# A change to a kernel

A Trainium2 kernel in raw Bass. Each change is traced through the code before it is run; then its result is given, and at the end why.

## The inputs

The reference program's inputs, by name, type and shape:

~~~text
L0_attn_query: float32 [1, 1024, 256]
L0_attn_w_q: float32 [256, 2048]
L0_attn_b_q: float32 [2048]
L0_attn_w_k: float32 [256, 2048]
L0_attn_b_k: float32 [2048]
L0_attn_w_v: float32 [256, 2048]
L0_attn_b_v: float32 [2048]
L0_attn_w_o: float32 [2048, 256]
L0_attn_b_o: float32 [256]
L0_ffn_gate_w: float32 [32, 256]
L0_ffn_gate_bias: float32 [32]
L0_ffn_w1: float32 [32, 256, 128]
L0_ffn_w2: float32 [32, 128, 256]
L0_ffn_w3: float32 [32, 256, 128]
L0_ffn_shared_gate: float32 [256, 256]
L0_ffn_shared_up: float32 [256, 256]
L0_ffn_shared_down: float32 [256, 256]
L0_c: float32 [1, 256]
L0_wmod: float32 [256, 1536]
L1_attn_Wqkv_w: float32 [4096, 256]
L1_attn_Wqkv_b: float32 [4096]
L1_attn_lambda_q1: float32 [128]
L1_attn_lambda_k1: float32 [128]
L1_attn_lambda_q2: float32 [128]
L1_attn_lambda_k2: float32 [128]
L1_attn_subln_w: float32 [256]
L1_attn_out_w: float32 [256, 2048]
L1_attn_out_b: float32 [256]
L1_ffn_gate_w: float32 [704, 256]
L1_ffn_up_w: float32 [704, 256]
L1_ffn_down_w: float32 [256, 704]
L1_ffn_gate_s: float32 [704]
L1_ffn_up_s: float32 [704]
L1_ffn_down_s: float32 [256]
L1_c: float32 [1, 256]
L1_wmod: float32 [256, 1536]
L2_attn_Wq: float32 [256, 256]
L2_attn_bq: float32 [256]
L2_attn_Wk: float32 [256, 256]
L2_attn_bk: float32 [256]
L2_attn_Wv: float32 [256, 256]
L2_attn_bv: float32 [256]
L2_attn_Wo: float32 [256, 256]
L2_attn_bo: float32 [256]
L2_ffn_w_gate: float32 [1024, 256]
L2_ffn_w_up: float32 [1024, 256]
L2_ffn_w_down: float32 [256, 1024]
L2_c: float32 [1, 256]
L2_wmod: float32 [256, 1536]
L3_attn_W_in: float32 [256, 256]
L3_attn_b_in: float32 [256]
L3_attn_W_gx: float32 [8, 32, 16]
L3_attn_b_gx: float32 [8, 16]
L3_attn_W_ga: float32 [8, 32, 16]
L3_attn_b_ga: float32 [8, 16]
L3_attn_a_real: float32 [128]
L3_attn_a_imag: float32 [128]
L3_attn_W_out: float32 [256, 256]
L3_attn_b_out: float32 [256]
L3_ffn_W_base: float32 [256, 256]
L3_ffn_b_base: float32 [256]
L3_ffn_router_W: float32 [8, 256]
L3_ffn_A: float32 [8, 16, 256]
L3_ffn_Bw: float32 [8, 256, 16]
L3_c: float32 [1, 256]
L3_wmod: float32 [256, 1536]
~~~

## The kernel

This version passes the check below. Parts that the changes do not touch are left out, as marked.

~~~python
from contextlib import ExitStack
import numpy as np
import concourse.bass as bass
from concourse import mybir
F32 = mybir.dt.float32
BF16 = mybir.dt.bfloat16
U32 = mybir.dt.uint32
I32 = mybir.dt.int32
ALU = mybir.AluOpType
ACT = mybir.ActivationFunctionType
AX_X = mybir.AxisListType.X
P = 128
TOKENS = 1024
TILES = TOKENS // P
# ... lines 15 to 34 left out
class Core:
    def __init__(self, nc, ctx):
# ... lines 37 to 58 left out
        self.stats = sb("stats", [P, TILES, 6], F32)
# ... lines 60 to 67 left out
        self.norm_sems = {key: self.sem("norm_" + key) for key in
                          ("stats", "mv", "veps", "rstd", "xn", "transposed", "ht_kept",
# ... lines 70 to 93 left out
class Norm:
# ... lines 95 to 99 left out
    def stats(self, dve, i):
        core, s = self.core, self.s
        dve.bn_stats(core.stats[:, i, :], core.x[:, i, :]).then_inc(s["stats"], 1)
        dve.wait_ge(s["stats"], self.count(i))
        dve.bn_aggr(core.mv[:, i, :], core.stats[:, i, :]).then_inc(s["mv"], 1)
        dve.wait_ge(s["mv"], self.count(i))
        dve.tensor_scalar(core.veps[:, i:i + 1], core.mv[:, i, 1:2], LN_EPS, None, ALU.add).then_inc(s["veps"], 1)
# ... lines 107 to 111 left out
    def scale(self, dve, i):
        core, s = self.core, self.s
        dve.wait_ge(s["rstd"], self.count(i))
        dve.tensor_scalar(core.xn[:, i, :], core.x[:, i, :], core.mv[:, i, 0:1], core.rstd[:, i:i + 1],
                          ALU.subtract, ALU.mult).then_inc(s["xn"], 1)
    def turn(self, pe, i, banks):
        core, s = self.core, self.s
        pe.wait_ge(s["xn"], self.count(i))
        if i >= 2:
            pe.wait_ge(s["ht_kept"], self.count(i - 2))
        for k in range(KT):
            last = pe.transpose(banks[i % 2][:, k * P:k * P + P], core.xn[:, i, k * P:k * P + P], core.ident[:])
        last.then_inc(s["transposed"], 1)
    def keep(self, act, i, banks):
# ... lines 126 to 130 left out
        for k in range(KT):
            last = act.activation(core.ht[:, k, i * P:i * P + P], banks[i % 2][:, k * P:k * P + P], ACT.Identity,
                                  scale=modc[:, 2 * self.which, k:k + 1], bias=modc[:, 2 * self.which + 1, k:k + 1])
# ... lines 134 to 171 left out
        before = 5 * self.layer
# ... lines 173 to 187 left out
def start(core, A):
    nc = core.nc
    norm = Norm(core, 0)
    mod = Modulation(core, 0, 4, 5)
    banks = [core.ps[:, b, :] for b in range(2)]
    with ExitStack() as ctx:
# ... lines 194 to 219 left out
        def _(dve):
            dve.wait_ge(core.s_x, 16)
            for i in range(TILES):
                norm.stats(dve, i)
                if i >= 1:
                    norm.scale(dve, i - 1)
# ... lines 226 to 228 left out
            norm.scale(dve, TILES - 1)
# ... lines 230 to 236 left out
        def _(pe):
            pe.wait_ge(s_const, 8)
            mod.products(pe)
            for i in range(TILES):
                norm.turn(pe, i, banks)
def causal_blocks(i):
    return i + 1
def attention_l0(core, A, norm):
    nc = core.nc
    HEADS, HD = 16, 128
    PAIRS = HEADS // 2
    STEPS = 2 * TILES
# ... lines 249 to 253 left out
    before = [sum(chunks[:s]) for s in range(STEPS + 2)]
# ... lines 255 to 260 left out
    index_of = {(b, what): n for n, b, what in GROUPS.values()}
    FIRST = ((0, "k0"), (0, "q0"), (0, "k1"), (0, "q1"), (0, "v0"), (0, "v1"), (1, "k0"))
    NG, NF = len(GROUPS), len(FIRST)
    with ExitStack() as ctx:
        w = carve(core.early, *2 * [(3 * KT * HD + 2,)])
        probs, probs_t, *qt = carve(core.arena, (2, TOKENS), (2, TILES, P), (TOKENS,), (TOKENS,))
        bias_v = core.sb("bias_v", [P, HEADS], F32, ctx)
# ... lines 268 to 272 left out
        att = core.sb("att", [P, HEADS, TOKENS], F32, ctx)
        wo = core.sb("wo", [P, HEADS, D], F32, ctx)
# ... lines 275 to 286 left out
        turned = core.sem("turned", ctx)
        turned_kept = core.sem("turned_kept", ctx)
        valued = core.sem("valued", ctx)
        att_kept = core.sem("att_kept", ctx)
# ... lines 291 to 295 left out
        T = [ps[:, 4, :], ps[:, 5, :]]
# ... lines 297 to 301 left out
        def _(sp):
# ... lines 303 to 313 left out
            sp.dma_start(w[1][:], A["l0_wqkv"][HEADS - 1]).then_inc(w_sem[1], 16)
            sp.wait_ge(att_kept, 4 * PAIRS + 1)
            core.load_arena(sp, A, 0)
        @block.tensor
        def _(pe):
# ... lines 319 to 336 left out
            def scores(p, s):
                b, i = (s // TILES) % 2, s % TILES
                pe.wait_ge(exped, STEPS * p + s - 2 + 1 + CREDIT)
                n = causal_blocks(i) * P
                for c in range(0, n, BANK):
                    e = min(n, c + BANK)
                    pe.matmul(S[s % 2][:, c:e], qt[b][:, i * P:i * P + P], kt[b][:, c:e], start=True, stop=(e < n))
                pe.matmul(S[s % 2][:, n - P:n], core.ident_bf[:], core.causal_bf[:], start=False,
                          stop=True).then_inc(scored, 1)
            def transposes(p, s):
                i = s % TILES
                pe.wait_ge(normed, STEPS * p + s + 1)
                for c in range(chunks[s]):
                    pe.wait_ge(turned_kept, PER_PAIR * p + before[s] + c - 2 + 1 + CREDIT)
                    tb = T[(before[s] + c) % 2]
# ... lines 352 to 354 left out
                    last.then_inc(turned, 1)
            def values(p, s):
                b, i = s // TILES, s % TILES
                if i % 4 == 0:
                    pe.wait_ge(att_kept, 4 * p + s // 4 + 1)
                for j in range(causal_blocks(i)):
                    if j % 4 == 0:
                        pe.wait_ge(turned_kept, PER_PAIR * p + before[s] + j // 4 + 1 + CREDIT)
                    last = pe.matmul(V[:, (i % 4) * P:(i % 4) * P + P], v[b][:, j, :], probs_t[:, s % 2, j, :],
                                     start=(j == 0), stop=(j == causal_blocks(i) - 1))
                last.then_inc(valued, 1)
            def pair(p, is_last):
                for s in range(2, STEPS + 2):
# ... lines 368 to 371 left out
                    if s < STEPS or not is_last:
                        scores(p, s)
# ... lines 374 to 386 left out
                    values(p, s - 2)
            pe.sem_inc(valued, CREDIT)
            pe.wait_ge(core.early_in, 16)
            for n, (b, what) in enumerate(FIRST):
                group(b, what, n)
                if n == 5:
                    pe.wait_ge(kept, 4)
                    scores(0, 0)
                    scores(0, 1)
# ... lines 396 to 400 left out
            pe.wait_ge(att_kept, 4 * PAIRS + 1)
            for i in range(TILES):
                if i >= 2:
                    pe.wait_ge(added, i - 1)
                for h in range(HEADS):
                    last = pe.matmul(S[i % 2][:, 0:D], att[:, h, i * P:i * P + P], wo[:, h, :],
                                     start=(h == 0), stop=(h == HEADS - 1))
                last.then_inc(outed, 1)
                if i >= 1:
                    norm.turn(pe, i - 1, T)
            norm.turn(pe, TILES - 1, T)
        @block.scalar
        def _(act):
            act.sem_inc(exped, CREDIT)
# ... lines 415 to 426 left out
            def exps(p, s):
                n = causal_blocks(s % TILES) * P
                act.wait_ge(maxed, STEPS * p + s + 1)
                if s >= 2:
                    act.wait_ge(turned, turned_by(p, s - 2))
                act.activation(probs[:, s % 2, 0:n], S[s % 2][:, 0:n], ACT.Exp, bias=nmax[:, s % 2:s % 2 + 1],
                               accum_out=rsum[:, s % 2:s % 2 + 1]).then_inc(exped, 1)
            def pair(p, is_last):
                for s in range(2, STEPS + 2 * (not is_last)):
                    exps(p, s)
# ... lines 437 to 440 left out
            for n, (b, what) in enumerate(FIRST):
                if what[0] != "q":
                    keep(b, what, n)
                if n == 5:
                    exps(0, 0)
                    exps(0, 1)
# ... lines 447 to 449 left out
            for i in range(TILES):
                norm.keep(act, i, T)
# ... lines 452 to 456 left out
        def _(dve):
            dve.sem_inc(turned_kept, CREDIT)
            dve.sem_inc(att_kept, 1)
# ... lines 460 to 467 left out
            def keep_att(p, s):
                dve.wait_ge(valued, STEPS * p + s + 1 + CREDIT)
                h, c = 2 * p + s // TILES, (s % TILES) // 4
                dve.tensor_scalar(att[:, bass.ds(h, 1), c * BANK:c * BANK + BANK].rearrange("p a t -> p (a t)"), V,
                                  bias_v[:, bass.ds(h, 1)], None, ALU.add).then_inc(att_kept, 1)
            def maxes(p, s):
                n = causal_blocks(s % TILES) * P
                dve.wait_ge(scored, STEPS * p + s + 1)
                dve.tensor_reduce(nmax[:, s % 2:s % 2 + 1], S[s % 2][:, 0:n], AX_X, ALU.max,
                                  negate=True).then_inc(maxed, 1)
            def scale_rows(p, s):
                n = causal_blocks(s % TILES) * P
                dve.wait_ge(exped, STEPS * p + s + 1 + CREDIT)
                dve.reciprocal(rinv[:, s % 2:s % 2 + 1], rsum[:, s % 2:s % 2 + 1]).then_inc(inverted, 1)
                dve.wait_ge(inverted, STEPS * p + s + 1)
                dve.tensor_scalar(probs[:, s % 2, 0:n], probs[:, s % 2, 0:n], rinv[:, s % 2:s % 2 + 1], None,
                                  ALU.mult).then_inc(normed, 1)
            def keep_turned(p, s):
                i = s % TILES
                for c in range(chunks[s]):
                    m = min(4, causal_blocks(i) - 4 * c)
                    dve.wait_ge(turned, PER_PAIR * p + before[s] + c + 1)
                    if c == 0:
                        dve.wait_ge(valued, STEPS * p + s - 2 + 1 + CREDIT)
                    dve.tensor_copy(probs_t[:, s % 2, 4 * c:4 * c + m, :],
                                    T[(before[s] + c) % 2][:, 0:m * P].rearrange("p (t d) -> p t d", t=m)
                                    ).then_inc(turned_kept, 1)
            def pair(p, is_last):
                for s in range(2, STEPS + 2):
                    if s < STEPS or not is_last:
                        maxes(p, s)
                    if s - 1 < STEPS or not is_last:
                        keep_turned(p, s - 1)
                    if s < STEPS or not is_last:
                        scale_rows(p, s)
                    if s in GROUPS and GROUPS[s][2][0] == "q" and not (is_last and s >= TILES):
                        keep_q(GROUPS[s][1], GROUPS[s][2], NG * p + NF + GROUPS[s][0])
                    if (s - 2) % 4 == 3:
                        keep_att(p, s - 2)
# ... lines 507 to 510 left out
            maxes(0, 0)
            scale_rows(0, 0)
            maxes(0, 1)
            keep_turned(0, 0)
            scale_rows(0, 1)
# ... lines 516 to 520 left out
def add_gated(dve, core, which, b, b_loaded, loaded, gated, gated_done, outs, outed, added, norm):
# ... lines 522 to 527 left out
    for i in range(TILES):
# ... lines 529 to 532 left out
        if norm is not None:
            dve.wait_ge(gated_done, 2 + i + 1)
            norm.stats(dve, i)
            norm.scale(dve, i)
EXPERTS, TOP, GROUPS_OF, TOP_GROUPS, GROUP = 32, 4, 4, 2, 8
# ... lines 538 to 559 left out
def route(core, A, slots_in, idx, wk, shared, picked, wexp, loaded):
    nc = core.nc
    x, xn, ht, ps = core.x, core.xn, core.ht, core.ps
    with ExitStack() as ctx:
# ... lines 564 to 566 left out
        scores = buf("scores", [P, TILES, EXPERTS])
# ... lines 568 to 597 left out
        step = core.sem("route_step", ctx)
# ... lines 599 to 679 left out
        def _(act):
            act.wait_ge(gated, 1)
            act.activation(scores[:].rearrange("p t e -> p (t e)"), logits, ACT.Sigmoid).then_inc(sigmoid_done, 1)
# ... lines 683 to 692 left out
        def _(dve):
            done = [0]
            def after(ins):
                ins.then_inc(step, 1)
                done[0] += 1
                dve.wait_ge(step, done[0])
# ... lines 699 to 705 left out
            after(dve.tensor_tensor(sc[:], scores[:], gbias[:].rearrange("p (a e) -> p a e", a=1).to_broadcast([P, TILES, EXPERTS]), ALU.add))
# ... lines 707 to 742 left out
            for i in range(TILES):
                last = dve.tensor_tensor(prod[:, i, :, :], hot[:, i, :, :], scores[:, i:i + 1, :].to_broadcast([P, TOP, EXPERTS]), ALU.mult)
# ... lines 745 to 768 left out
def experts(core, A, slots_in, slots_out, wexp, loaded):
# ... lines 770 to 773 left out
    with ExitStack() as ctx:
# ... lines 775 to 781 left out
        turned = core.sem("e_turned", ctx)
# ... lines 783 to 791 left out
        T = [ps[:, b, 0:D].rearrange("p (k t) -> p k t", k=KT) for b in range(2)]
# ... lines 793 to 804 left out
        def _(pe):
            pe.sem_inc(downed, CREDIT)
            pe.sem_inc(upped, CREDIT)
            def turn(g, r):
                q = RING * g + r
                pe.wait_ge(rows_loaded[r], 16 * (g + 1))
                pe.wait_ge(bt_kept, q - 2 + 1 + CREDIT)
                for k in range(KT):
                    last = pe.transpose(T[r % 2][:, k, :], rows[r][:, k * P:k * P + P], core.ident[:])
                last.then_inc(turned, 1)
# ... lines 815 to 833 left out
            def round_(g, is_last):
                for r in range(RING):
                    if r + 1 < RING:
                        turn(g, r + 1)
                    elif not is_last:
                        turn(g + 1, 0)
# ... lines 840 to 843 left out
            turn(0, 0)
# ... lines 845 to 848 left out
        def _(act):
            act.sem_inc(bt_kept, CREDIT)
            def keep_turned(g, r):
                q = RING * g + r
                act.wait_ge(turned, q + 1)
                act.wait_ge(upped, q - 2 + 1 + CREDIT)
                for k in range(KT):
                    last = act.activation(bt[r % 2][:, k, :], T[r % 2][:, k, :], ACT.Identity,
                                          scale=core.modc[:, 2, k:k + 1], bias=core.modc[:, 3, k:k + 1])
                last.then_inc(bt_kept, 1)
# ... lines 859 to 863 left out
            def round_(g, is_last):
                for r in range(RING):
                    if r + 1 < RING:
                        keep_turned(g, r + 1)
                    elif not is_last:
                        keep_turned(g + 1, 0)
# ... lines 870 to 875 left out
            keep_turned(0, 0)
# ... lines 877 to 880 left out
        def _(dve):
            dve.sem_inc(hid_done, CREDIT)
            dve.sem_inc(res_kept, CREDIT)
# ... lines 884 to 912 left out
def combine(core, slots_out, idx, wk, shared, picked, norm):
    nc = core.nc
    with ExitStack() as ctx:
        gathered = [core.sem(f"gathered{i}", ctx) for i in range(TILES // 2)]
        step = core.sem("c_step", ctx)
# ... lines 918 to 933 left out
        def _(pe):
            for i in range(TILES):
                norm.turn(pe, i, banks)
# ... lines 937 to 941 left out
        def _(dve):
            n = 0
            for i in range(TILES):
                if i % 2 == 0:
                    dve.wait_ge(gathered[i // 2], 2 * 16 * TOP)
                for k in range(TOP):
                    j = i * TOP + k
                    dve.scalar_tensor_tensor(out=shared[:, i, :], in0=picked[:, j, :], scalar=wk[:, j:j + 1],
                                             in1=shared[:, i, :], op0=ALU.mult, op1=ALU.add).then_inc(step, 1)
                    n += 1
                    dve.wait_ge(step, n)
                dve.tensor_tensor(shared[:, i, :], shared[:, i, :], core.gate[:, 1, :], ALU.mult).then_inc(step, 1)
                n += 1
                dve.wait_ge(step, n)
                dve.tensor_tensor(core.x[:, i, :], core.x[:, i, :], shared[:, i, :], ALU.add).then_inc(step, 1)
                n += 1
                dve.wait_ge(step, n)
                norm.stats(dve, i)
                if i >= LAG:
                    norm.scale(dve, i - LAG)
            for i in range(TILES - LAG, TILES):
                norm.scale(dve, i)
def attention_l1(core, A, norm):
    nc = core.nc
    GROUPS, HD, MAPS = 4, 128, 2
    VD = 2 * HD
    STEPS = 2 * TILES
# ... lines 969 to 972 left out
    LAST = STEPS + 2
    chunks = [(causal_blocks(s % TILES) + 3) // 4 for s in range(LAST + 1)]
# ... lines 975 to 988 left out
    for s in range(3, LAST + 1):
# ... lines 990 to 997 left out
    with ExitStack() as ctx:
# ... lines 999 to 1037 left out
        turned = core.sem("turned", ctx)
# ... lines 1039 to 1050 left out
        T = [ps[:, 4, :], ps[:, 5, :]]
# ... lines 1052 to 1064 left out
        def turn_bank(g, kind, t, c):
            return T[turn_no(0 if not isinstance(g, int) else g, kind, t, c) % 2]
        def active(t, is_last):
            return t < STEPS or not is_last
# ... lines 1069 to 1097 left out
        def _(pe):
# ... lines 1099 to 1119 left out
            def scores(g, s, m):
                b, i = (s // TILES) % 2, s % TILES
                pe.wait_ge(exped, MICRO * g + MAPS * (s - 1) + m + 1 + CREDIT)
                n = causal_blocks(i) * P
                for c in range(0, n, BANK):
                    e = min(n, c + BANK)
                    pe.matmul(S[m][:, c:e], q[b][m][:, i * P:i * P + P], k[m][:, c:e], start=True, stop=(e < n))
                pe.matmul(S[m][:, n - P:n], core.ident_bf[:], core.causal_bf[:], start=False,
                          stop=True).then_inc(scored, 1)
            def turn(g, t):
                pe.wait_ge(mixed_done, STEPS * g + t + 1 + CREDIT)
                for c in range(chunks[t]):
                    n = turn_no(g, "p", t, c)
                    to = turn_bank(g, "p", t, c)
                    pe.wait_ge(turned_kept, n - 2 + 1 + CREDIT)
                    for j in range(4 * c, min(4 * c + 4, causal_blocks(t % TILES))):
                        last = pe.transpose(to[:, (j % 4) * P:(j % 4) * P + P], mixed[:, t % 2, j * P:j * P + P],
                                            core.ident[:])
                    last.then_inc(turned, 1)
            def turn_out(g, t):
# ... lines 1140 to 1145 left out
                last.then_inc(turned, 1)
            def values(g, t):
                pe.wait_ge(o_kept, STEPS * g + t + 1)
                n = causal_blocks(t % TILES)
                for j in range(n):
                    if j % 4 == 0:
                        pe.wait_ge(turned_kept, turn_no(g, "p", t, j // 4) + 1 + CREDIT)
                    last = pe.matmul(O, mixed_t[:, t % 2, j, :], v[:, j, :], start=(j == 0), stop=(j == n - 1))
                last.then_inc(valued, 1)
            def kv_group(g, is_last):
                for s in range(3, LAST + 1):
# ... lines 1157 to 1164 left out
                    if active(s, is_last):
                        for m in range(MAPS):
                            scores(g, s, m)
                    if active(s - 1, is_last):
                        turn(g, s - 1)
# ... lines 1170 to 1184 left out
                    if active(s - 2, is_last):
                        values(g, s - 2)
# ... lines 1187 to 1189 left out
            pe.sem_inc(valued, CREDIT)
            pe.sem_inc(turned, 2)
            for n, what in enumerate(FIRST):
# ... lines 1193 to 1195 left out
                if n == 4:
                    pe.wait_ge(kept, 4)
                    for m in range(MAPS):
                        scores(0, 0, m)
            for s in (1, 2):
                for m in range(MAPS):
                    scores(0, s, m)
                turn(0, s - 1)
            pe.wait_ge(kept, NF - 1)
            values(0, 0)
# ... lines 1206 to 1210 left out
            for i in range(TILES):
# ... lines 1212 to 1217 left out
                if i >= 1:
                    norm.turn(pe, i - 1, T)
            norm.turn(pe, TILES - 1, T)
        @block.scalar
        def _(act):
            act.sem_inc(exped, CREDIT)
            act.sem_inc(o_kept, 1)
# ... lines 1225 to 1234 left out
            def exps(g, s, m):
                n = causal_blocks(s % TILES) * P
                act.wait_ge(maxed, MICRO * g + MAPS * s + m + 1)
                act.wait_ge(mixed_done, STEPS * g + s - 2 + 1 + CREDIT)
                act.activation(ex[:, s % 2, m, 0:n], S[m][:, 0:n], ACT.Exp, bias=nmax[:, s % 2, m:m + 1],
                               accum_out=rsum[:, s % 2, m:m + 1]).then_inc(exped, 1)
            def keep_o(g, t):
# ... lines 1242 to 1245 left out
                act.activation(osq[:, t % 2, :], o[:, t % 2, :], ACT.Square, scale=float(VD) ** -0.5,
                               accum_out=ssq[:, t % 2:t % 2 + 1]).then_inc(squared, 1)
            def kv_group(g, is_last):
                for s in range(3, LAST + 1):
                    if active(s, is_last):
                        for m in range(MAPS):
                            exps(g, s, m)
# ... lines 1253 to 1255 left out
                    if active(s - 2, is_last):
# ... lines 1257 to 1262 left out
            for s in range(3):
                for m in range(MAPS):
                    exps(0, s, m)
# ... lines 1266 to 1269 left out
            for i in range(TILES):
                norm.keep(act, i, T)
# ... lines 1272 to 1289 left out
        def _(dve):
            dve.sem_inc(turned_kept, CREDIT + 2)
            dve.sem_inc(mixed_done, CREDIT)
            dve.sem_inc(on_done, CREDIT)
            dve.wait_ge(lam_loaded, 32)
            for j in range(2):
                dve.tensor_tensor_reduce(out=lam_rows[:, 2 * j, :], in0=lam_rows[:, 2 * j, :], in1=lam_rows[:, 2 * j + 1, :],
                                         scale=1.0, scalar=0.0, op0=ALU.mult, op1=ALU.add,
# ... lines 1298 to 1317 left out
            def maxes(g, s):
                n = causal_blocks(s % TILES) * P
                for m in range(MAPS):
                    dve.wait_ge(scored, MICRO * g + MAPS * s + m + 1)
                    dve.tensor_reduce(nmax[:, s % 2, m:m + 1], S[m][:, 0:n], AX_X, ALU.max,
                                      negate=True).then_inc(maxed, 1)
            def turned_by(g, kind, t):
                return turn_no(g, kind, t, chunks[t] - 1 if kind == "p" else 0) + 1
            def mix(g, s):
# ... lines 1327 to 1336 left out
                if s >= 2:
                    dve.wait_ge(turned, turned_by(g, "p", s - 2))
                dve.scalar_tensor_tensor(out=mixed[:, b, 0:n], in0=ex[:, b, 0, 0:n], scalar=rinv[:, b, 0:1],
                                         in1=ex[:, b, 1, 0:n], op0=ALU.mult, op1=ALU.add).then_inc(mixed_done, 1)
            def keep_turned(g, t):
                for c in range(chunks[t]):
                    m = min(4, causal_blocks(t % TILES) - 4 * c)
                    dve.wait_ge(turned, turn_no(g, "p", t, c) + 1)
                    if c == 0:
                        dve.wait_ge(valued, STEPS * g + t - 2 + 1 + CREDIT)
                    dve.tensor_copy(mixed_t[:, t % 2, 4 * c:4 * c + m, :],
                                    turn_bank(g, "p", t, c)[:, 0:m * P].rearrange("p (t d) -> p t d", t=m)
                                    ).then_inc(turned_kept, 1)
            def scale_rows(g, t):
                dve.wait_ge(rms_done, STEPS * g + t + 1)
                dve.wait_ge(turned, turned_by(g, "o", t - 2))
                dve.tensor_scalar(on[:, t % 2, :], o[:, t % 2, :], rms[:, t % 2:t % 2 + 1], None,
                                  ALU.mult).then_inc(on_done, 1)
            def keep_out(g, t):
                dve.wait_ge(turned, turn_no(g, "o", t, 0) + 1)
# ... lines 1357 to 1361 left out
            def kv_group(g, is_last):
                for s in range(3, LAST + 1):
                    if active(s, is_last):
                        maxes(g, s)
                    scale_rows(g, s - 3)
                    if active(s - 1, is_last):
                        keep_turned(g, s - 1)
                    if active(s, is_last):
# ... lines 1370 to 1377 left out
            for s in range(3):
                maxes(0, s)
                if s > 0:
                    keep_turned(0, s - 1)
# ... lines 1382 to 1387 left out
def swiglu(core, A, hidden, scaled, run, units_before, norm):
# ... lines 1389 to 1394 left out
    with ExitStack() as ctx:
# ... lines 1396 to 1412 left out
        def _(pe):
# ... lines 1414 to 1423 left out
            def down(c):
                pe.wait_ge(s["hid_done"], units_before + NF * (c + 1))
                for j in range(4):
# ... lines 1427 to 1434 left out
                    if c == 1:
                        for t in ((0, 1), (2, 3), (4,), (5, 6))[j]:
                            norm.turn(pe, t, turn_banks)
# ... lines 1438 to 1444 left out
            norm.turn(pe, TILES - 1, turn_banks)
        @block.scalar
        def _(act):
# ... lines 1448 to 1450 left out
            for n, (c, f) in enumerate(UNITS):
# ... lines 1452 to 1455 left out
                act.activation(sil[0:m, n % 2, :], ps[0:m, 2 * (n % 2), :], ACT.Silu,
                               scale=scales[0:m, 0, f:f + 1] if scaled else 1.0).then_inc(s["silued"], 1)
# ... lines 1458 to 1464 left out
        def _(dve):
# ... lines 1466 to 1485 left out
            def add(c):
                for j in range(4):
# ... lines 1488 to 1493 left out
                    norm.stats(dve, i)
                    if c == 1:
                        norm.scale(dve, i)
# ... lines 1497 to 1500 left out
            for i in range(4):
                norm.scale(dve, i)
            add(1)
def ffn_l1(core, A, norm):
    swiglu(core, A, 704, True, 0, 0, norm)
def ffn_l2(core, A, norm):
    swiglu(core, A, 1024, False, 1, 2 * len(range(0, 704, P)), norm)
def attention_l2(core, A, norm):
    nc = core.nc
    HEADS, HD = 4, 64
    STEPS = 2 * HEADS
    ROUNDS = TILES // 2
    SCALE = 0.5
    x, ht, ps = core.x, core.ht, core.ps
    with ExitStack() as ctx:
        w, bias = carve(core.early, (3, KT, D), (3, KT))
        wo = core.sb("wo", [P, KT, D], F32, ctx)
        bo = core.sb("bo", [P, D], F32, ctx)
        qt = core.sb("qt", [P, KT, TOKENS], F32, ctx)
        kt = core.sb("kt", [P, KT, TOKENS], F32, ctx)
        v = core.sb("v", [P, TILES, D], F32, ctx)
        qc = core.sb("qc", [P, 2, KT, P], F32, ctx)
        probs = core.sb("probs", [P, 2, TOKENS], F32, ctx)
        probs_t = core.sb("probs_t", [P, 2, TILES, P], F32, ctx)
        nmax = core.sb("nmax", [P, 2], F32, ctx)
        rsum = core.sb("rsum", [P, 2], F32, ctx)
        rinv = core.sb("rinv", [P, 2], F32, ctx)
        att = core.sb("att", [P, 2, KT, P], F32, ctx)
        gated = core.sb("gated", [P, 2, D], F32, ctx)
        wo_loaded = core.sem("wo_loaded", ctx)
        projected = core.sem("projected", ctx)
        kept = core.sem("kept", ctx)
        q_copied = core.sem("q_copied", ctx)
        scored = core.sem("scored", ctx)
        maxed = core.sem("maxed", ctx)
        exped = core.sem("exped", ctx)
        inverted = core.sem("inverted", ctx)
        normed = core.sem("normed", ctx)
        turned = core.sem("turned", ctx)
        turned_kept = core.sem("turned_kept", ctx)
        valued = core.sem("valued", ctx)
        att_kept = core.sem("att_kept", ctx)
        outed = core.sem("outed", ctx)
# ... lines 1544 to 1550 stand in the diff
        O = ps[:, 7, 0:D]
        GROUPS = [(part, m, c) for m in range(KT) for c in range(CHUNKS) for part in (0, 1)] + [(2, c, 0) for c in range(4)]
        block = ctx.enter_context(nc.Block(no_gpsimd_drain=True))
        @block.sync
        def _(sp):
            sp.dma_start(wo[:], A["l2_wo"]).then_inc(wo_loaded, 16)
            sp.dma_start(bo[:], A["l2_bo"].to_broadcast([P, D])).then_inc(wo_loaded, 16)
            core.load_arena(sp, A, 2)
# ... lines 1559 to 1565 stand in the diff
                if n >= 4:
                    pe.wait_ge(kept, n - 3)
                W = ps[:, 4 + n % 4, :]
                if part < 2:
                    for k in range(KT):
                        last = pe.matmul(W, w[:, part, k, m * P:m * P + P], ht[:, k, c * BANK:c * BANK + BANK],
                                         start=(k == 0), stop=(k == KT - 1))
                else:
                    for j in range(2):
                        t = (2 * m + j) * P
                        for k in range(KT):
                            last = pe.matmul(W[:, j * D:j * D + D], ht[:, k, t:t + P], w[:, part, k, :],
                                             start=(k == 0), stop=(k == KT - 1))
                last.then_inc(projected, 1)
            pe.wait_ge(kept, len(GROUPS))
            def scores(g, u):
                h, slot = u % HEADS, (u // HEADS) % 2
                if h == 0:
                    pe.wait_ge(q_copied, 2 * g + u // HEADS + 1)
                pe.wait_ge(exped, STEPS * g + u - 2 + 1 + CREDIT)
                r = HD * (h % 2)
                for c in range(CHUNKS):
                    last = pe.matmul(S[u % 2][:, c * BANK:c * BANK + BANK], qc[r:r + HD, slot, h // 2, :],
                                     kt[r:r + HD, h // 2, c * BANK:c * BANK + BANK], start=True, stop=True)
                last.then_inc(scored, 1)
            def turn(g, u):
                pe.wait_ge(normed, STEPS * g + u + 1)
                for c in range(2):
                    pe.wait_ge(turned_kept, 2 * (STEPS * g + u) + c - 2 + 1 + CREDIT)
                    for j in range(4):
                        last = pe.transpose(T[c][:, j * P:j * P + P], probs[:, u % 2, (4 * c + j) * P:(4 * c + j + 1) * P],
                                            core.ident[:])
                    last.then_inc(turned, 1)
            def values(g, u):
                h = u % HEADS
                if h == 0:
                    pe.wait_ge(att_kept, 2 * g + u // HEADS + 1)
                r = HD * (h % 2)
                for j in range(TILES):
                    if j % 4 == 0:
                        pe.wait_ge(turned_kept, 2 * (STEPS * g + u) + j // 4 + 1 + CREDIT)
                    last = pe.matmul(V[r:r + HD, h // 2, :], v[:, j, h * HD:h * HD + HD], probs_t[:, u % 2, j, :],
                                     start=(j == 0), stop=(j == TILES - 1))
                last.then_inc(valued, 1)
            def out(g, t):
                pe.wait_ge(att_kept, 2 * g + t + 1 + 1)
                pe.wait_ge(gated_done, 2 * g + t + 1)
                for k in range(KT):
# ... lines 1614 to 1633 stand in the diff
            act.sem_inc(exped, CREDIT)
            act.wait_ge(core.early_in, 48)
            for n, (part, m, c) in enumerate(GROUPS):
                if part == 0:
                    continue
                act.wait_ge(projected, n + 1)
                act.wait_ge(kept, n)
                W = ps[:, 4 + n % 4, :]
                if part == 1:
                    act.activation(kt[:, m, c * BANK:c * BANK + BANK], W, ACT.Identity,
                                   bias=bias[:, 1, m:m + 1]).then_inc(kept, 1)
                else:
                    act.activation(v[:, 2 * m:2 * m + 2, :], W.rearrange("p (t d) -> p t d", t=2),
# ... lines 1647 to 1653 stand in the diff
                act.wait_ge(valued, STEPS * g + HEADS * (t + 1) + CREDIT)
                act.wait_ge(outed, 2 * g + t - 1 + 1)
# ... lines 1656 to 1668 stand in the diff
            round_(ROUNDS - 1, True)
            for i in range(TILES):
                norm.keep(act, i, T)
        @block.gpsimd
        def _(pool):
            for i in range(TILES):
                norm.root(pool, i)
        @block.vector
        def _(dve):
            dve.sem_inc(turned_kept, CREDIT)
            dve.sem_inc(gated_done, 1)
            dve.wait_ge(core.early_in, 48)
            for n, (part, m, c) in enumerate(GROUPS):
                if part:
                    continue
                dve.wait_ge(projected, n + 1)
                if n > 0:
                    dve.wait_ge(kept, n)
                dve.tensor_scalar(qt[:, m, c * BANK:c * BANK + BANK], ps[:, 4 + n % 4, :], bias[:, 0, m:m + 1], SCALE,
                                  ALU.add, ALU.mult).then_inc(kept, 1)
            dve.wait_ge(wo_loaded, 32)
            dve.tensor_tensor(gated[:, 0, :], core.gate[:, 0, :], bo[:], ALU.mult).then_inc(bo_done, 1)
            dve.wait_ge(bo_done, 1)
            dve.tensor_tensor(x[:], x[:], gated[:, 0:1, :].to_broadcast([P, TILES, D]), ALU.add).then_inc(bo_done, 1)
            dve.wait_ge(bo_done, 2)
            dve.wait_ge(kept, len(GROUPS))
            def copy_q(g, t):
                tile = 2 * g + t
                at = slice(tile * P, tile * P + P) if isinstance(g, int) else bass.ds(tile * P, P)
                dve.tensor_copy(qc[:, t % 2, :, :], qt[:, :, at]).then_inc(q_copied, 1)
            def maxes(g, u):
                dve.wait_ge(scored, STEPS * g + u + 1)
                dve.tensor_reduce(nmax[:, u % 2:u % 2 + 1], S[u % 2], AX_X, ALU.max, negate=True).then_inc(maxed, 1)
            def scale_rows(g, u):
                dve.wait_ge(exped, STEPS * g + u + 1 + CREDIT)
                dve.reciprocal(rinv[:, u % 2:u % 2 + 1], rsum[:, u % 2:u % 2 + 1]).then_inc(inverted, 1)
                dve.wait_ge(inverted, STEPS * g + u + 1)
                dve.tensor_scalar(probs[:, u % 2, :], probs[:, u % 2, :], rinv[:, u % 2:u % 2 + 1], None,
# ... lines 1707 to 1713 stand in the diff
                                    T[c].rearrange("p (t d) -> p t d", t=4)).then_inc(turned_kept, 1)
            def add(g, t):
                dve.wait_ge(outed, 2 * g + t + 1 + 1)
                dve.tensor_tensor(gated[:, t, :], O, core.gate[:, 0, :], ALU.mult).then_inc(gated_done, 1)
                dve.wait_ge(gated_done, 2 * g + t + 1 + 1)
# ... lines 1719 to 1755 stand in the diff
def recurrence_l3(core, A, norm):
    nc = core.nc
    x, ht, ps = core.x, core.ht, core.ps
    FRAMES = TOKENS // FRAME
    with ExitStack() as ctx:
        def buf(name, shape=(P, TOKENS), dt=F32):
            return core.sb("r_" + name, list(shape), dt, ctx)
        w_in, w_g, cols = carve(core.early, (KT, D), (2, KT, P), (6,))
        w_out = buf("w_out", (P, KT, D))
        b_out = buf("b_out", (P, D))
        xh = buf("xh", (P, KT, TOKENS))
        gx = buf("gx")
        ga = buf("ga")
        c = buf("c", (P, 16))
        r1 = buf("r1")
        r2 = buf("r2")
        th = buf("th")
        keep = buf("keep")
        phi = buf("phi")
        ends = buf("ends", (P, FRAMES))
        ends_k = buf("ends_k", (P, FRAMES))
        ends_f = buf("ends_f", (P, FRAMES))
        base = buf("base", (P, FRAMES + 1))
        ones = buf("ones", (P, FRAMES))
        f1 = buf("f1")
        f2 = buf("f2")
        k1 = buf("k1")
        k2 = buf("k2")
        sin1 = buf("sin1")
        cos1 = buf("cos1")
        sin2 = buf("sin2")
        cos2 = buf("cos2")
        zr = buf("zr")
        zi = buf("zi")
        m1 = buf("m1")
        m2 = buf("m2")
        sr = buf("sr")
        si = buf("si")
        h = buf("h", (P, KT, TOKENS))
        gated = buf("gated", (P, 2, D))
# ... lines 1796 to 1800 left out
        step = core.sem("r_step", ctx)
# ... lines 1802 to 1813 left out
        bo_done = core.sem("r_bo", ctx)
# ... lines 1815 to 1831 left out
        def _(pe):
# ... lines 1833 to 1848 left out
            for i in range(TILES):
# ... lines 1850 to 1855 left out
                if i >= 1:
                    norm.turn(pe, i - 1, turn_banks)
            norm.turn(pe, TILES - 1, turn_banks)
        @block.scalar
        def _(act):
# ... lines 1861 to 1871 left out
            act.activation(c[:, 2:3], c[:, 1:2], ACT.Exp, scale=-1.0).then_inc(a_exp, 1)
            act.wait_ge(c_ready, 2)
            act.activation(r2[:], ga[:], ACT.Exp, scale=c[:, 8:9]).then_inc(decayed, 1)
            act.activation(r1[:], ga[:], ACT.Exp, scale=c[:, 9:10]).then_inc(decayed, 1)
            for n, (dst, src) in enumerate(((cos2, f2), (sin2, f1))):
                act.wait_ge(angle, n + 1)
                act.activation(dst[:], src[:], ACT.Sin, scale=TURN).then_inc(waved, 1)
# ... lines 1879 to 1881 left out
            act.activation(sr[:], k1[:], ACT.Sqrt, scale=0.5).then_inc(rooted, 1)
            for n, (dst, src) in enumerate(((cos1, f2), (sin1, f1))):
                act.wait_ge(angle, n + 3)
                act.activation(dst[:], src[:], ACT.Sin, scale=TURN).then_inc(waved, 1)
# ... lines 1886 to 1888 left out
        def _(dve):
            done = [0]
            def after(ins):
                ins.then_inc(step, 1)
                done[0] += 1
                dve.wait_ge(step, done[0])
# ... lines 1895 to 1967 left out
            add_gated(dve, core, 0, b_out, out_loaded, 32, gated, bo_done, [ps[:, i % 4, 0:D] for i in range(TILES)],
                      outed, added, norm)
def lora_l3(core, A):
# ... lines 1971 to 1974 left out
    with ExitStack() as ctx:
# ... lines 1976 to 1987 left out
        step = core.sem("l_step", ctx)
        picked_done = core.sem("picked_done", ctx)
        turned = core.sem("l_turned", ctx)
# ... lines 1991 to 1993 left out
        bo_done = core.sem("l_bo", ctx)
# ... lines 1995 to 2001 left out
        def _(pe):
# ... lines 2003 to 2008 left out
            for i in range(TILES):
# ... lines 2010 to 2012 left out
                pe.transpose(ps[:, 3 + i % 2, 0:P], picked[:, i, :], core.ident[:]).then_inc(turned, 1)
# ... lines 2014 to 2022 left out
        def _(act):
            for i in range(TILES):
                act.wait_ge(turned, i + 1)
                act.activation(inner[:, i, :], ps[:, 3 + i % 2, 0:P], ACT.Copy).then_inc(inner_kept, 1)
        @block.vector
        def _(dve):
            done = [0]
            def after(ins):
                ins.then_inc(step, 1)
                done[0] += 1
                dve.wait_ge(step, done[0])
# ... lines 2034 to 2053 left out
            add_gated(dve, core, 1, b_base, core.arena_in, 64, gated, bo_done, [ps[:, 5 + i % 2, 0:D] for i in range(TILES)],
                      outed, added, None)
def pack(inputs):
# ... lines 2057 to 2067 left out
    out["l0_bv"] = a["L0_attn_b_v"].reshape(heads, hd).T
# ... lines 2069 to 2071 left out
    out["arena0"] = beside(rows_by_partition(a["L0_ffn_gate_w"].T), on_all(a["L0_ffn_gate_bias"]),
# ... lines 2073 to 2089 left out
    out["l1_subln"] = a["L1_attn_subln_w"].reshape(KT, P).T
    out["l1_wo"] = rows_by_partition(a["L1_attn_out_w"].T)
# ... lines 2092 to 2094 left out
    wd = np.pad(a["L1_ffn_down_w"].T, ((0, full - inter), (0, 0)))
    s = np.stack([np.pad(a[f"L1_ffn_{n}_s"], (0, full - inter)) for n in ("gate", "up")])
    out["arena1"] = beside(rows_by_partition(a["L1_ffn_gate_w"].T), rows_by_partition(a["L1_ffn_up_w"].T),
# ... lines 2098 to 2102 left out
    out["arena2"] = beside(*(rows_by_partition(a[f"L2_ffn_w_{n}"].T) for n in ("gate", "up", "down")))
# ... lines 2104 to 2114 left out
    out["arena3"] = beside(rows_by_partition(inner.T), rows_by_partition(a["L3_ffn_W_base"].T),
# ... lines 2116 to 2152 left out
~~~

## The check

Each version is built for the chip and then run in the instruction-level simulator with its race detector on. The run must end, and the outputs must be finite and agree with the reference within bounds. A version can fail by a data race, a semaphore race, a deadlock, NaN or inf, wrong values, a read of memory that it has not written, or a refusal by the build. The simulator fills memory that was never written with NaN and refuses most reads of bytes that still belong to an earlier tile. The race detector takes semaphore waits and drains, with what follows from them, as order. Queue order serves between TensorE's matmuls and transposes, except in the row-tile case below; on another engine it does not order a compute instruction's write after an earlier compute instruction's read, whatever the distance. It also counts as data races, when nothing orders them, two engines on one PSUM bank and 32-partition quadrant, reads included; two matmuls from different row tiles of one tiling mode into one bank and quadrant; and two Pool instructions in which different Q7 cores both read or both write the same 16 partitions, the cores being counted from each operand's start partition. A wait on an engine's compute instruction covers its earlier compute instructions. Most reads of SBUF or PSUM bytes last written under another tensor's name are refused, padding included.

## Change 1, to the kernel above

~~~diff
--- before.py
+++ after.py
@@ -1544,7 +1544,9 @@
         gated_done = core.sem("gated_done", ctx)
         bo_done = core.sem("bo_done", ctx)
         CREDIT = 2
-        TURN_CREDIT = 4
+        LAST = STEPS + 4
+        def active(u, is_last):
+            return u < STEPS or not is_last
         S = [ps[:, 0:2, :].rearrange("p a b -> p (a b)"), ps[:, 2:4, :].rearrange("p a b -> p (a b)")]
         T = [ps[:, 4, :], ps[:, 5, :]]
         V = ps[:, 6, 0:KT * P].rearrange("p (k q) -> p k q", k=KT)
@@ -1559,7 +1561,6 @@
         @block.tensor
         def _(pe):
             pe.sem_inc(valued, CREDIT)
-            pe.sem_inc(turned, TURN_CREDIT)
             pe.sem_inc(outed, 1)
             pe.wait_ge(core.early_in, 48)
             for n, (part, m, c) in enumerate(GROUPS):
@@ -1614,20 +1615,29 @@
                     last = pe.matmul(O, att[:, t, k, :], wo[:, k, :], start=(k == 0), stop=(k == KT - 1))
                 last.then_inc(outed, 1)
             def round_(g, is_last):
-                for u in range(1, STEPS + 1):
-                    if not (is_last and u == STEPS):
+                for u in range(HEADS, LAST):
+                    if active(u, is_last):
                         scores(g, u)
-                    turn(g, u - 1)
-                    if u == HEADS + 1:
-                        out(g, 0)
-                    values(g, u - 1)
-                out(g, 1)
-            scores(0, 0)
+                    if active(u - 1, is_last):
+                        turn(g, u - 1)
+                    if is_last and u == LAST - 2:
+                        for i in range(5):
+                            norm.turn(pe, i, T)
+                    if u == 7 or u == 11:
+                        out(g, u // 8)
+                    if active(u - 2, is_last):
+                        values(g, u - 2)
+            for u in range(HEADS):
+                scores(0, u)
+                if u >= 1:
+                    turn(0, u - 1)
+                if u >= 2:
+                    values(0, u - 2)
             pe.wait_ge(wo_loaded, 32)
             with pe.Fori(0, ROUNDS - 1) as g:
                 round_(g, False)
             round_(ROUNDS - 1, True)
-            for i in range(TILES):
+            for i in range(5, TILES):
                 norm.turn(pe, i, T)
         @block.scalar
         def _(act):
@@ -1647,7 +1657,8 @@
                                    ACT.Copy).then_inc(kept, 1)
             def exps(g, u):
                 act.wait_ge(maxed, STEPS * g + u + 1)
-                act.wait_ge(turned, 2 * (STEPS * g + u - 2) + 2 + TURN_CREDIT)
+                if u >= 2:
+                    act.wait_ge(turned, 2 * (STEPS * g + u - 2) + 2)
                 act.activation(probs[:, u % 2, :], S[u % 2], ACT.Exp, bias=nmax[:, u % 2:u % 2 + 1],
                                accum_out=rsum[:, u % 2:u % 2 + 1]).then_inc(exped, 1)
             def keep_att(g, t):
@@ -1656,13 +1667,14 @@
                 for k in range(KT):
                     last = act.activation(att[:, t, k, :], V[:, k, :], ACT.Identity, bias=bias[:, 2, k:k + 1])
                 last.then_inc(att_kept, 1)
-            exps(0, 0)
+            for u in range(HEADS):
+                exps(0, u)
             def round_(g, is_last):
-                for u in range(1, STEPS + 1):
-                    if not (is_last and u == STEPS):
+                for u in range(HEADS, LAST):
+                    if active(u, is_last):
                         exps(g, u)
-                    if u % HEADS == 0:
-                        keep_att(g, u // HEADS - 1)
+                    if u == 5 or u == 9:
+                        keep_att(g, u // 8)
             act.sem_inc(att_kept, 1)
             with act.Fori(0, ROUNDS - 1) as g:
                 round_(g, False)
@@ -1707,7 +1719,7 @@
                                   ALU.mult).then_inc(normed, 1)
             def keep_turned(g, u):
                 for c in range(2):
-                    dve.wait_ge(turned, 2 * (STEPS * g + u) + c + 1 + TURN_CREDIT)
+                    dve.wait_ge(turned, 2 * (STEPS * g + u) + c + 1)
                     if c == 0:
                         dve.wait_ge(valued, STEPS * g + u - 2 + 1 + CREDIT)
                     dve.tensor_copy(probs_t[:, u % 2, 4 * c:4 * c + 4, :],
@@ -1719,37 +1731,39 @@
                 tile = 2 * g + t
                 at = slice(tile, tile + 1) if isinstance(g, int) else bass.ds(tile, 1)
                 dve.tensor_tensor(x[:, at, :], x[:, at, :], gated[:, t:t + 1, :], ALU.add).then_inc(bo_done, 1)
+            def step(g, u, is_last):
+                if active(u, is_last):
+                    maxes(g, u)
+                if u >= 1 and active(u - 1, is_last):
+                    keep_turned(g, u - 1)
+                if active(u, is_last):
+                    scale_rows(g, u)
             def round_(g, is_last):
-                for u in range(1, STEPS + 1):
-                    if not (is_last and u == STEPS):
-                        if u == 1:
-                            copy_q(g, 1)
-                        if u == HEADS + 1 and not is_last:
-                            copy_q(g, 2)
-                        maxes(g, u)
-                    keep_turned(g, u - 1)
-                    if not (is_last and u == STEPS):
-                        scale_rows(g, u)
-                    if is_last and u <= TILES - 2:
-                        norm.stats(dve, u - 1)
-                        norm.scale(dve, u - 1)
-                    if u == HEADS + 1:
+                for u in range(HEADS, LAST):
+                    if u == 6 and not is_last:
+                        copy_q(g, 2)
+                    if u == 10 and not is_last:
+                        copy_q(g, 3)
+                    step(g, u, is_last)
+                    if u == 7:
                         add(g, 0)
-                    if is_last and u == TILES:
-                        dve.wait_ge(bo_done, 2 + TILES - 1)
-                        norm.stats(dve, TILES - 2)
-                        norm.scale(dve, TILES - 2)
+                    if is_last:
+                        if u == 10:
+                            dve.wait_ge(bo_done, 2 + TILES - 1)
+                        if u < 11:
+                            norm.stats(dve, u - HEADS)
+                            norm.scale(dve, u - HEADS)
                 add(g, 1)
-                if is_last:
-                    dve.wait_ge(bo_done, 2 + TILES)
-                    norm.stats(dve, TILES - 1)
-                    norm.scale(dve, TILES - 1)
             copy_q(0, 0)
-            maxes(0, 0)
-            scale_rows(0, 0)
+            copy_q(0, 1)
+            for u in range(HEADS):
+                step(0, u, False)
             with dve.Fori(0, ROUNDS - 1) as g:
                 round_(g, False)
             round_(ROUNDS - 1, True)
+            dve.wait_ge(bo_done, 2 + TILES)
+            norm.stats(dve, TILES - 1)
+            norm.scale(dve, TILES - 1)
 ROUND = 1.5 * 2.0 ** 23
 TURN = 6.283185
 FRAME = 64
~~~

### Trace

1. The diff, in order.
 - Constants: `TURN_CREDIT` goes; `LAST = STEPS + 4` and `active` arrive.
 - PE start: `pe.sem_inc(turned, TURN_CREDIT)` is removed.
 - PE rounds: `u` runs over `range(HEADS, LAST)`, with values trailing scores by two. A prologue runs `u` = 0 to 3 with `scores`, `turn`, `values`. Five `norm.turn` calls move into the last round.
 - ACT `exps`: the wait on `turned` loses its credit and is skipped for u < 2.
 - ACT rounds: the prologue is `exps(0, 0..3)`; `keep_att` moves to u = 5 and 9.
 - DVE `keep_turned`: the wait on `turned` loses the credit.
 - DVE rounds: a `step` helper, `copy_q` at u = 6 and 10, `add(g, 0)` at u = 7, and moved norm statistics.

2. Numbers. TILES is 8, HEADS is 4, so STEPS = 8, ROUNDS = 4, LAST = 12. A round runs u = 4 to 11; u = 8 to 11 are the next round's steps 0 to 3. `active(u, True)` is false from 8 on, so round 3 only drains there.

3. `turned` without credit. Each `turn` increments it twice. `keep_turned(0, 0)` waits for 1 and then 2. `exps(0, 2)` waits `2 * (8*0 + 2 - 2) + 2` = 2, that is, the transposes that read `probs[:, 0, :]`. `exps(0, 3)` waits 4. The values left without a wait, u = 0 and 1, are the first writers of their slots. The removed increment and the removed addends agree.

4. Query copies. Before the prologue `copy_q(0, 0)` and `copy_q(0, 1)` bring `q_copied` to 2; `scores(0, 4)` waits 2. `copy_q(g, 2)` at u = 6 gives 2g + 3, which `scores(g, 8)` wants. Does it overwrite slot 0 of `qc` under a matmul? The DVE has already passed `dve.wait_ge(scored, STEPS * g + u + 1)` for u = 5, which covers scores 0 to 3 of that tile. `copy_q(g, 3)` at u = 10 follows the wait for u = 9, covering 4 to 7, and makes 2g + 4, the value for u = 4 of round g + 1. The largest tile is 2*2 + 3 = 7, in range.

5. Score banks. `scores(g, u)` waits `exped` at 8g + u + 1. With the credit of 2 that means exp number u - 2 has finished, and that exp itself waited for the maximum. `S[u % 2]` is thus free on both readers.

6. The prologue on the PE, run by hand. u = 0: `scores(0, 0)`. u = 1: `scores(0, 1)`, then `turn(0, 0)`, which needs `normed` at 1. u = 2: `scores(0, 2)`, needing `exped` at 3, then `turn(0, 1)`, needing `normed` at 2, then `values(0, 0)`. u = 3 would give `scores(0, 3)`, `turn(0, 2)`, `values(0, 1)`.

7. What does `values(0, 0)` wait for? Its head is 0, so `pe.wait_ge(att_kept, 2 * g + u // HEADS + 1)` asks for 1. The writers of `att_kept` are two: `last.then_inc(att_kept, 1)` in `keep_att`, first called at u = 5 of a round, and `act.sem_inc(att_kept, 1)`. The DVE start credits only `turned_kept` and `gated_done`; the PE start credits only `valued` and `outed`. The sync block touches `wo_loaded`, and the ACT start credits `exped`.

8. Where does that credit stand? On the ACT queue it comes after `for u in range(HEADS): exps(0, u)`, just before the `Fori`. Earlier it followed only `exps(0, 0)`; now all four exps precede it.

9. Can ACT finish `exps(0, 3)` while the PE stands at `values(0, 0)`? `exps(0, 2)` needs `maxed` at 3 and `turned` at 2; scores 2 and `turn(0, 0)` are already issued, so it goes through. `exps(0, 3)` begins with `act.wait_ge(maxed, STEPS * g + u + 1)` = 4.

10. The fourth maximum is `maxes(0, 3)` in the DVE's `step(0, 3, False)`, behind `dve.wait_ge(scored, 4)`. Before it, steps 0 to 2 give three maxima, and `keep_turned(0, 0)` and `keep_turned(0, 1)` draw on turns 0 and 1, both issued. So the DVE reaches this wait.

11. The fourth `scored` is `scores(0, 3)`, at PE prologue trip u = 3, after `values(0, 0)` at trip 2. The PE is still at its wait for `att_kept`. The Trainium skill describes each engine as its own instruction stream synchronized through semaphores, so nothing later on the PE stream can feed `scored` past that blocking wait.

12. The ring is complete: PE `values(0, 0)` waits for `att_kept` 1; ACT gives it only after `exps(0, 3)`; that waits for `maxed` 4; DVE gives it only after `scored` 4; PE gives that only after `values(0, 0)`. No timing enters: all four are program order and fixed counts. Could a stale nonzero `att_kept` rescue it? The credit exists because the count starts at 0, and the next waits of 2g + t + 2 in `out` count from that same base.

13. Remaining places, briefly. `out(g, 0)` at u = 7 follows `values(g, 3)` and uses `att_kept` from `keep_att(g, 0)` at ACT u = 5; `out(g, 1)` at u = 11 pairs with u = 9. `add(g, 0)` at DVE u = 7 comes after step 7, and `out(g, 0)` needs nothing later from the DVE. `values(g, 8)` at PE u = 10 waits `att_kept` 2g + 3, given by `keep_att(g, 1)` at ACT u = 9, whose `valued` target is `values(g, 7)` at PE u = 9. Steady state looks consistent.

14. Last round. `norm.turn` for tiles 0 to 4 comes at u = 10, after `turn(3, 7)` at u = 8, in the same T banks. In `Norm.turn` only i >= 2 waits, on `ht_kept`. Whether `values(3, 7)` at u = 9, through its `turned_kept` wait, covers the DVE's reads of T: it waits for both chunks of step 7, so yes. ACT `norm.keep` follows its last round. None of this is reached.

15. Weighing. The only fault found is the ring of steps 7 to 12, met in the prologue of `attention_l2` on every schedule. The forecast is that the run stops there with PE, ACT and DVE waiting on one another, before any wrong value or race in the new order can appear.

Verdict before the run: it deadlocks (chance of passing: 3 in 100).

### Result

The version deadlocked.

~~~text
DeadlockException: Deadlock detected!
simulate(): machine quiescent with 14 timeline(s) still parked — deadlock:
  Core 0: PE waits for ACT, ACT waits for DVE, DVE waits for PE.
  The program has branches, so an instruction said to be still to come may never run.
  Core 0: PE is stuck at I-7315 (EventSemaphore, just before kernel.py:1608): att_kept_2 (Sem219) is 0 and must be >= 1. ACT I-7880 (EventSemaphore, just after kernel.py:1662) would add 1, but comes 2 instructions after I-7878, where ACT is stuck; 4 more instructions would add 
~~~

## Trying a fix

Step 12 found it: the message's PE stuck at I-7315 is `values(0, 0)`, with `att_kept_2` 0 of 1; ACT I-7880 is the credit, two instructions past I-7878 in `exps(0, 3)`. The message is cut. The credit must precede the prologue exps.

~~~diff
--- before.py
+++ after.py
@@ -1668,4 +1668,5 @@
                     last = act.activation(att[:, t, k, :], V[:, k, :], ACT.Identity, bias=bias[:, 2, k:k + 1])
                 last.then_inc(att_kept, 1)
+            act.sem_inc(att_kept, 1)
             for u in range(HEADS):
                 exps(0, u)
@@ -1676,5 +1677,4 @@
                     if u == 5 or u == 9:
                         keep_att(g, u // 8)
-            act.sem_inc(att_kept, 1)
             with act.Fori(0, ROUNDS - 1) as g:
                 round_(g, False)
~~~

With the credit ahead of `exps(0, 0)`, `values(0, 0)` passes and `scores(0, 3)` can feed `maxes(0, 3)` and `exps(0, 3)`. The total stays one, so `values(g, 4)` still needs `keep_att(g, 0)` for 2g + 2. The hidden risk is the part never reached: the shared T banks and `norm.turn` in the last round, and the reuse of `qc`. Their waits, followed by hand, hold, so a pass is likely. Chance of passing: 88 in 100.

The patched version passed the check.

The run confirms that one moved credit ends the deadlock and that the rest of the change passes; the patched version was not run on a chip. The patch cures the fault and gives up nothing of the change. The first lines of `Norm.keep` and the body of `Norm.count` are not printed, so for the `norm.turn` calls the try's claim that the waits hold rests in part on the run. One sentence of the try is too strong: "The credit must precede the prologue exps." The credit has to precede only `exps(0, 3)`, since `exps(0, 2)` needs nothing behind `values(0, 0)`.

## Why change 1 failed

An initial credit has to stand on its engine's stream before any work that depends on what the credited wait holds back. In the kernel before the change the credit followed only `exps(0, 0)`, which of the PE's work needs only the opening credit on `turned` and `scores(0, 0)`, both issued before any `values`.

The rule comes from the code's fixed counts and from the Trainium skill's architecture page: engines synchronize only through semaphores. A chip would hang too (not run); the debugging page lists unsatisfiable semaphore waits as a cause.

The trace in hindsight. The forecast was right, and by the real cause. Steps 7 to 12 decided it, and they hold.

Step 14 is inexact where it says that in `Norm.turn` only i >= 2 waits: every tile also waits, at `pe.wait_ge(s["xn"], self.count(i))`, and only the wait on `ht_kept` is limited to i >= 2.

The doubts closed in steps 3 to 5, 13 and 14 concern code that the failing run largely never reached. The patched version keeps that code and passes, so the simulator found no fault there. No second fault showed.

To carry over. When a prologue is lengthened so that a consumer's first wait moves ahead of a loop, check that the initial credit for that wait is issued before any work on the crediting engine that depends on the consumer's later instructions.
